# A change to a kernel

A Trainium2 kernel in Tile for eight cores. Each change is traced through the code before it is run; then its result is given, and at the end why.

## The inputs

From the reference program:

~~~python
kernel_name = 'mk_adaln_ffn_d1_seqx_r4_2280d0'
~~~

The reference program's inputs, by name, type and shape, before any split over the cores:

~~~text
x: bfloat16 [64, 64, 512]
cond_2048: bfloat16 [64, 512]
L0_cond_coupling: bfloat16 [512, 512]
L0_cond_bias: bfloat16 [512]
L0_ffn_gate_w: bfloat16 [8, 512]
L0_ffn_gate_bias: bfloat16 [8]
L0_ffn_shared_gw: bfloat16 [1408, 512]
L0_ffn_shared_dw: bfloat16 [512, 704]
L0_ffn_up_w: bfloat16 [8, 704, 512]
L0_ffn_down_w: bfloat16 [8, 512, 352]
~~~

## The kernel

This version passes the check below.

~~~python
import numpy as np
import concourse.bass as bass
from concourse import mybir
from concourse.masks import make_identity
F32 = mybir.dt.float32
BF = mybir.dt.bfloat16
U32 = mybir.dt.uint32
AF = mybir.ActivationFunctionType
OP = mybir.AluOpType
ET = mybir.EngineType
H, EPS, ALPHA, BETA, CL = 0.01, 0.08, 0.7, 0.8, 20.0
SHIFT = ALPHA / BETA
T = 64
GROUPS = [16, 16, 16, 12, 4]
ALL = [list(range(8))]
CS = [H / 2, H / 2, H, H / 6]
def linear_forms():
    e = np.eye(6)
    d, p, q, q2, q3, q4 = e
    a1, a2 = H / 2 * EPS, H * EPS
    p2 = p + a1 * (q - BETA * p)
    p3 = p + a1 * (q2 - BETA * p2)
    p4 = p + a2 * (q3 - BETA * p3)
    g1 = H / 2 * (d - p)
    d2 = q + H / 2 * (d - p2)
    d3 = q + H * (d - p3)
    en = (q2 + 2 * q3 - q) / 3 + H / 6 * (d - p4)
    pn = (p2 + 2 * p3 + p4 - p) / 3 + a2 / 6 * (q4 - BETA * p4)
    return np.stack([g1, d2, d3, en, pn])
LF = linear_forms()
KU = [-c / 3 for c in CS]
KV = [CS[0] + 1.0, CS[1], CS[2], CS[3] + 1.0 / 3]
def input_shard_spec():
    c = ("core_a", "core_b", "hbm")
    return {"x": (c, None, None), "cond_2048": (c, None)}
class Tasks:
    def __init__(self):
        self.q = {"pe": [], "act": [], "dve": [], "pool": []}
        self.now = 0
    def add(self, eng, cost, fn, deps=()):
        t = {"cost": cost, "fn": fn, "deps": list(deps), "at": None}
        self.q[eng].append(t)
        return t
    def run(self, eng, budget):
        Q = self.q[eng]
        while Q and Q[0]["cost"] <= budget and all(d["at"] is not None and d["at"] < self.now for d in Q[0]["deps"]):
            t = Q.pop(0)
            t["fn"]()
            t["at"] = self.now
            budget -= t["cost"]
    def flush(self):
        while any(self.q.values()):
            self.now += 1
            for e in ("pe", "act", "dve", "pool"):
                self.run(e, 2000)
def kernel(tc, ins, outs):
    nc = tc.nc
    V, S, G, PE = nc.vector, nc.scalar, nc.gpsimd, nc.tensor
    x, cond, out = ins["x"], ins["cond_2048"], outs[0]
    with tc.sbuf_pool(name="const", bufs=1) as cp, tc.sbuf_pool(name="wk", bufs=3) as wk, \
         tc.sbuf_pool(name="fw", bufs=4) as fw, tc.sbuf_pool(name="grp", bufs=2) as gp, \
         tc.psum_pool(name="ps", bufs=1) as pp, tc.psum_pool(name="gu", bufs=3) as pgu, \
         tc.psum_pool(name="acc", bufs=1) as pacc, tc.psum_pool(name="misc", bufs=1) as pm:
        CT = cp.tile([128, 4, 512], BF, name="CT")
        nc.sync.dma_start_transpose(out=CT[:], in_=ins["L0_cond_coupling"][:, :])
        XT = cp.tile([128, 4, 512], BF, name="XT")
        nc.sync.dma_start_transpose(out=XT[:], in_=x[:, :, :].rearrange("b t n -> (b t) n"))
        cb = cp.tile([8, 512], BF, name="cb")
        nc.scalar.dma_start(out=cb[:], in_=cond[:, :])
        bb = cp.tile([4, 128], BF, name="bb")
        nc.scalar.dma_start(out=bb[:], in_=ins["L0_cond_bias"].rearrange("(a b) -> a b", b=128))
        gwb = cp.tile([8, 512], BF, name="gwb")
        nc.scalar.dma_start(out=gwb[:], in_=ins["L0_ffn_gate_w"][:, :])
        gbias = cp.tile([128, 8], BF, name="gbias")
        nc.gpsimd.dma_start(out=gbias[:], in_=ins["L0_ffn_gate_bias"].rearrange("(o e) -> o e", o=1).to_broadcast([128, 8]))
        SGT = cp.tile([128, 4, 1408], BF, name="SGT")
        nc.sync.dma_start_transpose(out=SGT[:], in_=ins["L0_ffn_shared_gw"][:, :])
        SDT = cp.tile([128, 6, 512], BF, name="SDT")
        for j in range(5):
            nc.sync.dma_start_transpose(out=SDT[:, j:j + 1, :], in_=ins["L0_ffn_shared_dw"][:, j * 128:j * 128 + 128])
        UPT = [cp.tile([128, 4, 704], BF, name=f"UPT{e}") for e in range(8)]
        DNT = [cp.tile([128, 3, 512], BF, name=f"DNT{e}") for e in range(8)]
        for e in range(8):
            nc.sync.dma_start_transpose(out=UPT[e][:], in_=ins["L0_ffn_up_w"][e, :, :])
            for j in range(2):
                nc.sync.dma_start_transpose(out=DNT[e][:, j:j + 1, :], in_=ins["L0_ffn_down_w"][e, :, j * 128:j * 128 + 128])
        identf = cp.tile([128, 128], F32, name="identf")
        make_identity(nc, identf[:])
        identb = cp.tile([128, 128], BF, name="identb")
        V.tensor_copy(identb[:], identf[:])
        rag = cp.tile([128, 8, 4, 96], BF, name="rag")
        for e in range(8):
            nc.scalar.dma_start(out=rag[:, e, :, :], in_=ins["L0_ffn_down_w"][e, :, 256:352].rearrange("(a p) h -> p a h", p=128))
        rags = cp.tile([128, 4, 64], BF, name="rags")
        nc.scalar.dma_start(out=rags[:], in_=ins["L0_ffn_shared_dw"][:, 640:704].rearrange("(a p) h -> p a h", p=128))
        cbf = cp.tile([8, 512], F32, name="cbf")
        V.tensor_copy(cbf[:], cb[:])
        bbf = cp.tile([4, 128], F32, name="bbf")
        V.tensor_copy(bbf[:], bb[:])
        gwf = cp.tile([8, 512], F32, name="gwf")
        V.tensor_copy(gwf[:], gwb[:])
        gbf = cp.tile([128, 8], F32, name="gbf")
        V.tensor_copy(gbf[:], gbias[:])
        mps = pm.tile([128, 512], F32, name="mps")
        for k in range(4):
            PE.transpose(mps[:, k * 8:k * 8 + 8], cbf[:, k * 128:(k + 1) * 128], identf[:8, :8])
        PE.transpose(mps[:, 32:36], bbf[:, :], identf[:4, :4])
        for k in range(4):
            PE.transpose(mps[:, 64 + k * 8:72 + k * 8], gwf[:, k * 128:(k + 1) * 128], identf[:8, :8])
        qraw0 = cp.tile([128, 4, 8], F32, name="qraw0")
        V.tensor_copy(qraw0[:], mps[:, 0:32].rearrange("p (a b) -> p a b", a=4))
        p0 = cp.tile([128, 32], F32, name="p0")
        V.tensor_scalar(p0[:], mps[:, 0:32], -SHIFT, None, OP.add)
        biasS = cp.tile([128, 4], F32, name="biasS")
        V.tensor_scalar(biasS[:], mps[:, 32:36], -SHIFT, None, OP.add)
        GWT = cp.tile([128, 4, 8], F32, name="GWT")
        V.tensor_copy(GWT[:], mps[:, 64:96].rearrange("p (a b) -> p a b", a=4))
        Q3 = [cp.tile([128, 4, 8, 4], F32, name=f"Q3_{i}") for i in range(6)]
        for t_ in Q3:
            V.memset(t_[:], 0.0)
        DL = [cp.tile([128, 4, 32, 4], F32, name=f"DL{i}") for i in range(2)]
        for t_ in DL:
            G.memset(t_[:], 0.0)
            for s in range(4):
                G.memset(t_[:, s, :, 0:1], KU[s])
                G.memset(t_[:, s, :, 2:3], KV[s])
        DD = cp.tile([128, T, 4, 32], F32, name="DD")
        for s in range(4):
            for k in range(4):
                eng = (V, G)[k % 2]
                eng.tensor_scalar(DD[:, :, s, k * 8:k * 8 + 8].rearrange("p t b -> p b t"), XT[:, k, :].rearrange("p (b t) -> p b t", t=T),
                                  biasS[:, k:k + 1], float(LF[s, 0]), OP.add, OP.mult)
        iota8i = cp.tile([128, 8], mybir.dt.int32, name="iota8i")
        G.iota(iota8i[:], pattern=[[1, 8]], base=0, channel_multiplier=0)
        iota8 = cp.tile([128, 8], F32, name="iota8")
        V.tensor_copy(iota8[:], iota8i[:])
        every_out = out[:, :, :].rearrange("(r b) t n -> t b r n", b=8)
        TK = Tasks()
        def weight_tasks():
            for e in range(9):
                psr = {}
                w = 96 if e < 8 else 64
                def tr(e=e, psr=psr, w=w):
                    psr["t"] = pm.tile([128, 512], BF, name="mps")
                    for a in range(4):
                        src = rag[:, e, a, :] if e < 8 else rags[:, a, :]
                        PE.transpose(psr["t"][:w, a * 128:(a + 1) * 128], src, identb[:])
                def ev(lo, e=e, psr=psr, w=w):
                    dst = DNT[e][:w, 2, lo:lo + 256] if e < 8 else SDT[:w, 5, lo:lo + 256]
                    S.activation(dst, psr["t"][:w, lo:lo + 256], AF.Copy)
                a_ = TK.add("pe", 250, tr, [prev_ev] if e else [])
                TK.add("act", 310, lambda f=ev: f(0), [a_])
                prev_ev = TK.add("act", 310, lambda f=ev: f(256), [a_])
            return prev_ev
        def ffn(t0, ts, QF):
            n = ts * 8
            L = {}
            xn = gp.tile([128, 512], BF, name="xn")
            for i in range(ts):
                nc.sync.dma_start(out=xn[i * 8:i * 8 + 8, :], in_=x[:, t0 + i, :])
            QB = gp.tile([128, 4, 128], BF, name="QB")
            for c in range(2):
                tqb = TK.add("act", 310, lambda c=c: S.activation(QB[:, 2 * c:2 * c + 2, :n], QF[:, 2 * c:2 * c + 2, :n], AF.Copy))
            def tl(nm, shape, dt=F32):
                L[nm] = gp.tile(shape, dt, name=nm)
                return L[nm]
            def gate():
                L["lg"] = pm.tile([128, 512], F32, name="mps")
                for k in range(4):
                    PE.matmul(L["lg"][:n, 0:8], QF[:, k, :n], GWT[:, k, :], start=(k == 0), stop=(k == 3))
            def gact():
                S.activation(tl("lt", [128, 8])[:n], L["lg"][:n, 0:8], AF.Tanh, scale=0.5)
                S.activation(tl("ls", [128, 8])[:n], L["lg"][:n, 0:8], AF.Silu)
                S.activation(tl("lg_", [128, 8])[:n], L["lg"][:n, 0:8], AF.Copy)
            steps = [
                ("pool", lambda: G.tensor_scalar(tl("lm", [128, 8])[:n], L["lg_"][:n], -1.0, 0.0, OP.min, OP.add)),
                ("pool", lambda: G.tensor_scalar(tl("mk", [128, 8])[:n], L["lg_"][:n], -1.0, 0.0, OP.is_lt, OP.add)),
                ("pool", lambda: G.tensor_scalar(tl("s1", [128, 8])[:n], L["lt"][:n], 0.5, 0.5, OP.mult, OP.add)),
                ("dve", lambda: V.reciprocal(tl("lr", [128, 8])[:n], L["lm"][:n])),
                ("pool", lambda: G.tensor_tensor(tl("s2", [128, 8])[:n], L["ls"][:n], L["lr"][:n], OP.mult)),
                ("pool", lambda: G.tensor_tensor(tl("s3", [128, 8])[:n], L["s2"][:n], L["s1"][:n], OP.subtract)),
                ("pool", lambda: G.tensor_tensor(tl("s4", [128, 8])[:n], L["s3"][:n], L["mk"][:n], OP.mult)),
                ("pool", lambda: G.tensor_tensor(tl("sc", [128, 8])[:n], L["s4"][:n], L["s1"][:n], OP.add)),
                ("pool", lambda: G.tensor_tensor(tl("sb", [128, 8])[:n], L["sc"][:n], gbf[:n], OP.add)),
                ("dve", lambda: V.max(tl("mx", [128, 8])[:n], L["sb"][:n])),
                ("dve", lambda: V.max_index(tl("mi", [128, 8], U32)[:n], L["mx"][:n], L["sb"][:n])),
                ("dve", lambda: V.tensor_copy(tl("mif", [128, 2])[:n], L["mi"][:n, 0:2])),
                ("dve", lambda: V.scalar_tensor_tensor(tl("o1", [128, 8])[:n], iota8[:n], L["mif"][:n, 0:1], L["sc"][:n], OP.is_equal, OP.mult)),
                ("dve", lambda: V.scalar_tensor_tensor(tl("o2", [128, 8])[:n], iota8[:n], L["mif"][:n, 1:2], L["sc"][:n], OP.is_equal, OP.mult)),
                ("pool", lambda: G.tensor_tensor(tl("ws", [128, 8])[:n], L["o1"][:n], L["o2"][:n], OP.add)),
                ("dve", lambda: V.reduce_sum(tl("wsum", [128, 1])[:n], L["ws"][:n], axis=mybir.AxisListType.X)),
                ("dve", lambda: V.reciprocal(tl("wr", [128, 1])[:n], L["wsum"][:n])),
                ("dve", lambda: V.tensor_scalar(tl("we", [128, 8], BF)[:n], L["ws"][:n], L["wr"][:n, 0:1], None, OP.mult)),
            ]
            tg0 = TK.add("pe", 400, gate, [tqb] + ([self_prev["misc"]] if self_prev["misc"] else []))
            tga = TK.add("act", 300, gact, [tg0])
            prev, peng = tga, "act"
            for eng, f in steps:
                t_ = TK.add(eng, 75 if eng == "dve" else 150, f, [prev] if eng != peng else [])
                prev, peng = t_, eng
            tl("WE", [128, 8, 128], BF)
            tcp = prev
            for hf in range(2):
                def wmm(hf=hf):
                    L["wps"] = pm.tile([128, 512], F32, name="mps")
                    for e in range(4):
                        ee = hf * 4 + e
                        PE.matmul(L["wps"][:, e * 128:e * 128 + n], L["we"][:n, ee:ee + 1].to_broadcast([n, 128]), identb[:n, :n], start=True, stop=True)
                tm_ = TK.add("pe", 220, wmm, [tcp])
                for e2 in range(2):
                    def wcp(hf=hf, e2=e2):
                        S.activation(L["WE"][:, hf * 4 + e2 * 2:hf * 4 + e2 * 2 + 2, :n],
                                     L["wps"][:].rearrange("p (a b) -> p a b", a=4)[:, e2 * 2:e2 * 2 + 2, :n], AF.Copy)
                    tcp = TK.add("act", 310, wcp, [tm_])
            self_prev["misc"] = tcp
            tWE = tcp
            jobs = []
            for j in range(6):
                w = 128 if j < 5 else 64
                jobs.append((SGT, 704 + j * 128, j * 128, w, SDT[:w, j, :], None))
            for e in range(8):
                for j in range(3):
                    w = 128 if j < 2 else 96
                    jobs.append((UPT[e], j * 128, 352 + j * 128, w, DNT[e][:w, j, :], e))
            nj = len(jobs)
            st = [dict() for _ in jobs]
            dn_t = []
            def down_task(i, W, w, dn, e):
                def down():
                    if i == 0:
                        L["acc"] = pacc.tile([128, 512], F32, name="acc")
                    if i == 0:
                        PE.matmul(L["acc"][:n, :], identb[:n, :n], xn[:n, :], start=True, stop=False)
                    PE.matmul(L["acc"][:n, :], st[i]["h"][:w, :n], dn, start=False, stop=(i == nj - 1))
                deps = [st[i]["th"]]
                if i == 0 and self_prev["acc"]:
                    deps.append(self_prev["acc"])
                st[i]["td"] = TK.add("pe", 264, down, deps)
            LAG = 3
            for i, (W, go, uo, w, dn, e) in enumerate(jobs):
                d0 = [tqb]
                hist = self_prev["h"]
                if len(hist) >= 3:
                    d0.append(hist[-3])
                def mmp(hf, k0, i=i, W=W, os=(go, uo), w=w):
                    if hf == 0 and k0 == 0:
                        st[i]["gu"] = pgu.tile([128, 2, 128], F32, name="gu")
                    o = os[hf]
                    for k in range(k0, k0 + 2):
                        PE.matmul(st[i]["gu"][:w, hf, :n], W[:, k, o:o + w], QB[:, k, :n], start=(k == 0), stop=(k == 3))
                for hf in range(2):
                    for k0 in (0, 2):
                        t2 = TK.add("pe", 132, lambda hf=hf, k0=k0, f=mmp: f(hf, k0), d0)
                def act(i=i, w=w):
                    st[i]["sg"] = fw.tile([128, 128], BF, name="sg")
                    S.activation(st[i]["sg"][:w, :n], st[i]["gu"][:w, 0, :n], AF.Silu)
                t3 = TK.add("act", 160, act, [t2])
                half = [(0, n)] if n <= 64 else [(0, 64), (64, n)]
                def hmul(lo, hi, i=i, w=w):
                    if lo == 0:
                        st[i]["h"] = fw.tile([128, 128], BF, name="h")
                    V.tensor_tensor(st[i]["h"][:w, lo:hi], st[i]["sg"][:w, lo:hi], st[i]["gu"][:w, 1, lo:hi], OP.mult)
                for lo, hi in half:
                    t4 = TK.add("dve", 135, lambda lo=lo, hi=hi, f=hmul: f(lo, hi), [t3])
                self_prev["h"].append(t4)
                st[i]["th"] = t4
                if e is not None:
                    def wmul(i=i, w=w, e=e):
                        h2 = fw.tile([128, 128], BF, name="h2")
                        G.tensor_tensor(h2[:w, :n], st[i]["h"][:w, :n], L["WE"][:w, e, :n], OP.mult)
                        st[i]["h"] = h2
                    st[i]["th"] = TK.add("pool", 383, wmul, [t4, tWE])
                if i >= LAG:
                    down_task(i - LAG, *[jobs[i - LAG][a] for a in (0, 3, 4, 5)])
            for i in range(nj - LAG, nj):
                down_task(i, *[jobs[i][a] for a in (0, 3, 4, 5)])
            last = st[nj - 1]["td"]
            res = tl("res", [128, 512], BF)
            for c in range(2):
                lastd = TK.add("act", 270, lambda c=c: S.activation(res[:n, c * 256:(c + 1) * 256], L["acc"][:n, c * 256:(c + 1) * 256], AF.Copy), [last])
            self_prev["acc"] = lastd
            def send():
                every = gp.tile([128, 8, 512], BF, name="every")
                with tc.collective(replica_groups=ALL, shared_outs=[every[:n]], sems=1) as cc:
                    (recv,) = cc.sems
                    inc = cc.remote_dma_broadcast_einops(every[:n], res[:n], remote_sem=recv, repeat="R p f -> S p R f")
                    cc.wait_inc(recv, inc, acquire=[every[:n]])
                for i in range(ts):
                    nc.sync.dma_start(out=every_out[t0 + i], in_=every[i * 8:i * 8 + 8, :, :])
            TK.add("pool", 300, send, [lastd])
        self_prev = {"misc": None, "acc": None, "h": []}
        CH = [(0, 1), (1, 2), (2, 4)]
        with tc.manual_schedule(engines={ET.PE, ET.Activation, ET.DVE, ET.Pool}):
            self_prev["misc"] = weight_tasks()
            q3 = Q3[0]
            for c in range(3):
                V.tensor_copy(q3[:, :, :, c + 1], qraw0[:])
            qi = 1
            par = 0
            D = DL[0]
            def sc(nm, src, c):
                t_ = wk.tile([128, 32], F32, name=nm)
                S.activation(t_[:], src, AF.Copy, scale=float(c))
                return t_
            def add(nm, a, b):
                t_ = wk.tile([128, 32], F32, name=nm)
                G.tensor_tensor(t_[:], a, b, OP.add)
                return t_
            def vec(q3_):
                return q3_[:, :, :, 1].rearrange("p a b -> p (a b)")
            def gam1(D, t, p):
                V.scalar_tensor_tensor(D[:, 0, :, 3], p[:], float(LF[0, 1]), DD[:, t, 0, :], OP.mult, OP.add)
            p = p0
            gam1(D, 0, p)
            g2 = add("gm2", sc("g2", p[:], LF[1, 1])[:], DD[:, 0, 1, :])
            thsrc = qraw0
            t0 = 0
            first = True
            for ts in GROUPS:
                QF = gp.tile([128, 4, 128], F32, name="QF", bufs=3)
                for t in range(t0, t0 + ts):
                    for s in range(4):
                        TK.now += 1
                        th = []
                        for lo, hi in CH:
                            th_ = wk.tile([128, hi - lo, 8], BF, name=f"th{lo}")
                            src = thsrc[:, lo:hi, :] if s == 0 else q3[:, lo:hi, :, 1]
                            S.activation(th_[:], src, AF.Tanh)
                            th += [th_[:, i, :] for i in range(hi - lo)]
                        qv = vec(q3)
                        if s == 0:
                            if t > 0:
                                S.activation(QFp[:, :, qcol:qcol + 8], q3[:, :, :, 1], AF.Copy)
                            g3 = sc("g3", p[:], LF[2, 1])
                            g4 = sc("g4", p[:], LF[3, 1])
                            aq = sc("aq", qv, LF[3, 2])
                        elif s == 1:
                            x1 = sc("x1", qv, LF[2, 3])
                            x2 = sc("x2", qv, LF[3, 3])
                            pc = sc("pc", p[:], LF[4, 1])
                            cq = sc("cq", vec(qbase), LF[4, 2])
                        elif s == 2:
                            y1 = sc("y1", qv, LF[3, 4])
                            y2 = sc("y2", qv, LF[4, 4])
                            x3 = sc("x3", vec(q3prev), LF[4, 3])
                        TK.run("act", (170, 170, 310, 310)[s])
                        if s == 3:
                            pacc_ = wk.tile([128, 32], F32, name="pac")
                            V.scalar_tensor_tensor(pacc_[:], qv, float(LF[4, 5]), P2[:], OP.mult, OP.add)
                        As = wk.tile([128, 4, 8, 4], F32, name="As")
                        Af, qf = (a.rearrange("p a b c -> p (a b c)") for a in (As[:], q3[:]))
                        dfl = D[:, s, :, :].rearrange("p a b -> p (a b)")
                        if s == 0:
                            V.tensor_tensor_scan(Af[:, 0:64], qf[:, 0:64], dfl[:, 0:64], 0.0, OP.mult, OP.add)
                            V.tensor_tensor_scan(Af[:, 64:128], qf[:, 64:128], dfl[:, 64:128], 0.0, OP.mult, OP.add)
                            V.scalar_tensor_tensor(D[:, 1, :, 3], qv, float(LF[1, 2]), g2[:], OP.mult, OP.add)
                        else:
                            V.tensor_tensor_scan(Af[:], qf[:], dfl[:], 0.0, OP.mult, OP.add)
                            if s < 3:
                                TK.run("dve", 170)
                        if s == 0:
                            t3 = add("t3", add("gm3", g3[:], DD[:, t, 2, :])[:], qv)
                            e0 = add("e0", add("gm4", g4[:], DD[:, t, 3, :])[:], aq[:])
                            qbase = q3
                        elif s == 1:
                            G.tensor_tensor(D[:, 2, :, 3], t3[:], x1[:], OP.add)
                            e1 = add("e1", e0[:], x2[:])
                            P0 = add("P0", pc[:], cq[:])
                        elif s == 2:
                            G.tensor_tensor(D[:, 3, :, 3], e1[:], y1[:], OP.add)
                            P2 = add("P2", add("P1", P0[:], x3[:])[:], y2[:])
                        else:
                            pn = wk.tile([128, 32], F32, name="pn")
                            G.tensor_scalar(pn[:], pacc_[:], CL - SHIFT, -CL - SHIFT, OP.min, OP.max)
                            p = pn
                            if t + 1 < T:
                                Dn = DL[(t + 1) % 2]
                                gam1(Dn, t + 1, p)
                                g2 = add("gm2", sc("g2", p[:], LF[1, 1])[:], DD[:, t + 1, 1, :])
                        q3prev = q3
                        if s:
                            TK.run("pool", 390)
                        icw = [pp.tile([128, 4, hi - lo, 8], F32, name=f"ic{lo}") for lo, hi in CH]
                        ic = [a[:, 0, :, :] for a in icw]
                        def dst(m):
                            return icw[m][:, :, 0, :] if m < 2 else icw[2][:, :, m - 2, :]
                        def mm(m, k):
                            PE.matmul(dst(m), CT[:, k, m * 128:(m + 1) * 128], th[k].unsqueeze(1).to_broadcast([128, 4, 8]), start=(k == 0 and m != 3), stop=(k == 3), skip_group_check=True)
                        for k in range(2):
                            for m in range(4):
                                mm(m, k)
                        for m in range(4):
                            for k in (2, 3):
                                mm(m, k)
                        TK.run("pe", 490)
                        if s < 3:
                            qn = Q3[qi % 6]
                            qi += 1
                            for i, (lo, hi) in enumerate(CH):
                                w = (hi - lo) * 8
                                icf = ic[i].rearrange("p a b -> p (a b)")
                                V.scalar_tensor_tensor(qn[:, lo:hi, :, 1:4].rearrange("p a b c -> p (a b) c"),
                                                       icf.unsqueeze(2).to_broadcast([128, w, 3]), CS[s],
                                                       As[:, lo:hi, :, 3].rearrange("p a b -> p (a b)").unsqueeze(2).to_broadcast([128, w, 3]), OP.mult, OP.add)
                            q3 = qn
                        else:
                            qraw = wk.tile([128, 4, 8], F32, name="qraw")
                            for i, (lo, hi) in enumerate(CH):
                                V.scalar_tensor_tensor(qraw[:, lo:hi, :], ic[i], CS[s], As[:, lo:hi, :, 3], OP.mult, OP.add)
                            qn = Q3[qi % 6]
                            qi += 1
                            for lo, hi in ((0, 2), (2, 4)):
                                V.tensor_scalar(qn[:, lo:hi, :, 1:4].rearrange("p a b c -> p (a b) c"),
                                                qraw[:, lo:hi, :].rearrange("p a b -> p (a b)").unsqueeze(2).to_broadcast([128, 16, 3]), CL, -CL, OP.min, OP.max)
                            q3 = qn
                            thsrc = qraw
                            QFp, qcol = QF, (t - t0) * 8
                            if t + 1 < T:
                                D = Dn
                        TK.run("dve", 140)
                if t == T - 1:
                    S.activation(QFp[:, :, qcol:qcol + 8], q3[:, :, :, 1], AF.Copy)
                TK.now += 1
                print("TASKS", t0, {k: (len(v), sum(a["cost"] for a in v)) for k, v in TK.q.items()}, flush=True)
                pend = (t0, ts, QF)
                t0 += ts
                if t == T - 1:
                    ffn(*pend)
                else:
                    ffn(*pend)
            TK.flush()
~~~

## The check

Each version is built for the chip and then run in the instruction-level simulator with its race detector on. The run must end, and the outputs must be finite and agree with the reference within bounds. A version can fail by a data race, a semaphore race, a deadlock, NaN or inf, wrong values, a read of memory that it has not written, or a refusal by the build. The simulator fills memory that was never written with NaN and refuses most reads of bytes that still belong to an earlier tile. Tile gives a tile its slot at its first write; tiles of one tag take their slots in the order in which the code first writes them, while other ready work may be reordered; a deadlock over slots is found when the kernel is built.

## Change 1, to the kernel above

~~~diff
--- before.py
+++ after.py
@@ -37,17 +37,24 @@
     def __init__(self):
         self.q = {"pe": [], "act": [], "dve": [], "pool": []}
         self.now = 0
-    def add(self, eng, cost, fn, deps=()):
-        t = {"cost": cost, "fn": fn, "deps": list(deps), "at": None}
+    def add(self, eng, cost, fn, deps=(), after=()):
+        t = {"cost": cost, "fn": fn, "deps": list(deps), "after": list(after), "at": None}
         self.q[eng].append(t)
         return t
+    def ready(self, t):
+        return all(d["at"] is not None and d["at"] < self.now for d in t["deps"]) and all(d["at"] is not None for d in t["after"])
     def run(self, eng, budget):
         Q = self.q[eng]
-        while Q and Q[0]["cost"] <= budget and all(d["at"] is not None and d["at"] < self.now for d in Q[0]["deps"]):
-            t = Q.pop(0)
-            t["fn"]()
-            t["at"] = self.now
-            budget -= t["cost"]
+        i = 0
+        while i < min(len(Q), 12):
+            if Q[i]["cost"] <= budget and self.ready(Q[i]):
+                t = Q.pop(i)
+                t["fn"]()
+                t["at"] = self.now
+                budget -= t["cost"]
+                i = 0
+            else:
+                i += 1
     def flush(self):
         while any(self.q.values()):
             self.now += 1
@@ -194,26 +201,6 @@
             ]
             tg0 = TK.add("pe", 400, gate, [tqb] + ([self_prev["misc"]] if self_prev["misc"] else []))
             tga = TK.add("act", 300, gact, [tg0])
-            prev, peng = tga, "act"
-            for eng, f in steps:
-                t_ = TK.add(eng, 75 if eng == "dve" else 150, f, [prev] if eng != peng else [])
-                prev, peng = t_, eng
-            tl("WE", [128, 8, 128], BF)
-            tcp = prev
-            for hf in range(2):
-                def wmm(hf=hf):
-                    L["wps"] = pm.tile([128, 512], F32, name="mps")
-                    for e in range(4):
-                        ee = hf * 4 + e
-                        PE.matmul(L["wps"][:, e * 128:e * 128 + n], L["we"][:n, ee:ee + 1].to_broadcast([n, 128]), identb[:n, :n], start=True, stop=True)
-                tm_ = TK.add("pe", 220, wmm, [tcp])
-                for e2 in range(2):
-                    def wcp(hf=hf, e2=e2):
-                        S.activation(L["WE"][:, hf * 4 + e2 * 2:hf * 4 + e2 * 2 + 2, :n],
-                                     L["wps"][:].rearrange("p (a b) -> p a b", a=4)[:, e2 * 2:e2 * 2 + 2, :n], AF.Copy)
-                    tcp = TK.add("act", 310, wcp, [tm_])
-            self_prev["misc"] = tcp
-            tWE = tcp
             jobs = []
             for j in range(6):
                 w = 128 if j < 5 else 64
@@ -235,9 +222,33 @@
                 deps = [st[i]["th"]]
                 if i == 0 and self_prev["acc"]:
                     deps.append(self_prev["acc"])
-                st[i]["td"] = TK.add("pe", 264, down, deps)
+                st[i]["td"] = TK.add("pe", 264, down, deps, [st[i - 1]["td"]] if i else [])
+            rt = {}
+            def routing():
+                prev, peng = tga, "act"
+                for eng, f in steps:
+                    t_ = TK.add(eng, 75 if eng == "dve" else 150, f, [prev] if eng != peng else [], [prev] if eng == peng else [])
+                    prev, peng = t_, eng
+                tl("WE", [128, 8, 128], BF)
+                tcp = prev
+                for hf in range(2):
+                    def wmm(hf=hf):
+                        L["wps"] = pm.tile([128, 512], F32, name="mps")
+                        for e in range(4):
+                            ee = hf * 4 + e
+                            PE.matmul(L["wps"][:, e * 128:e * 128 + n], L["we"][:n, ee:ee + 1].to_broadcast([n, 128]), identb[:n, :n], start=True, stop=True)
+                    tm_ = TK.add("pe", 220, wmm, [tcp])
+                    for e2 in range(2):
+                        def wcp(hf=hf, e2=e2):
+                            S.activation(L["WE"][:, hf * 4 + e2 * 2:hf * 4 + e2 * 2 + 2, :n],
+                                         L["wps"][:].rearrange("p (a b) -> p a b", a=4)[:, e2 * 2:e2 * 2 + 2, :n], AF.Copy)
+                        tcp = TK.add("act", 310, wcp, [tm_])
+                self_prev["misc"] = tcp
+                rt["tWE"] = tcp
             LAG = 3
             for i, (W, go, uo, w, dn, e) in enumerate(jobs):
+                if i == 2:
+                    routing()
                 d0 = [tqb]
                 hist = self_prev["h"]
                 if len(hist) >= 3:
@@ -248,20 +259,22 @@
                     o = os[hf]
                     for k in range(k0, k0 + 2):
                         PE.matmul(st[i]["gu"][:w, hf, :n], W[:, k, o:o + w], QB[:, k, :n], start=(k == 0), stop=(k == 3))
+                t2 = None
                 for hf in range(2):
                     for k0 in (0, 2):
-                        t2 = TK.add("pe", 132, lambda hf=hf, k0=k0, f=mmp: f(hf, k0), d0)
+                        t2 = TK.add("pe", 132, lambda hf=hf, k0=k0, f=mmp: f(hf, k0), d0, [t2] if t2 else ([self_prev["gu"]] if self_prev["gu"] else []))
+                self_prev["gu"] = t2
                 def act(i=i, w=w):
                     st[i]["sg"] = fw.tile([128, 128], BF, name="sg")
                     S.activation(st[i]["sg"][:w, :n], st[i]["gu"][:w, 0, :n], AF.Silu)
                 t3 = TK.add("act", 160, act, [t2])
-                half = [(0, n)] if n <= 64 else [(0, 64), (64, n)]
+                half = [(0, n)]
                 def hmul(lo, hi, i=i, w=w):
                     if lo == 0:
                         st[i]["h"] = fw.tile([128, 128], BF, name="h")
                     V.tensor_tensor(st[i]["h"][:w, lo:hi], st[i]["sg"][:w, lo:hi], st[i]["gu"][:w, 1, lo:hi], OP.mult)
                 for lo, hi in half:
-                    t4 = TK.add("dve", 135, lambda lo=lo, hi=hi, f=hmul: f(lo, hi), [t3])
+                    t4 = TK.add("dve", 200, lambda lo=lo, hi=hi, f=hmul: f(lo, hi), [t3])
                 self_prev["h"].append(t4)
                 st[i]["th"] = t4
                 if e is not None:
@@ -269,7 +282,7 @@
                         h2 = fw.tile([128, 128], BF, name="h2")
                         G.tensor_tensor(h2[:w, :n], st[i]["h"][:w, :n], L["WE"][:w, e, :n], OP.mult)
                         st[i]["h"] = h2
-                    st[i]["th"] = TK.add("pool", 383, wmul, [t4, tWE])
+                    st[i]["th"] = TK.add("pool", 383, wmul, [t4, rt["tWE"]])
                 if i >= LAG:
                     down_task(i - LAG, *[jobs[i - LAG][a] for a in (0, 3, 4, 5)])
             for i in range(nj - LAG, nj):
@@ -288,7 +301,7 @@
                 for i in range(ts):
                     nc.sync.dma_start(out=every_out[t0 + i], in_=every[i * 8:i * 8 + 8, :, :])
             TK.add("pool", 300, send, [lastd])
-        self_prev = {"misc": None, "acc": None, "h": []}
+        self_prev = {"misc": None, "acc": None, "h": [], "gu": None}
         CH = [(0, 1), (1, 2), (2, 4)]
         with tc.manual_schedule(engines={ET.PE, ET.Activation, ET.DVE, ET.Pool}):
             self_prev["misc"] = weight_tasks()
@@ -311,8 +324,6 @@
             def gam1(D, t, p):
                 V.scalar_tensor_tensor(D[:, 0, :, 3], p[:], float(LF[0, 1]), DD[:, t, 0, :], OP.mult, OP.add)
             p = p0
-            gam1(D, 0, p)
-            g2 = add("gm2", sc("g2", p[:], LF[1, 1])[:], DD[:, 0, 1, :])
             thsrc = qraw0
             t0 = 0
             first = True
@@ -331,55 +342,51 @@
                         if s == 0:
                             if t > 0:
                                 S.activation(QFp[:, :, qcol:qcol + 8], q3[:, :, :, 1], AF.Copy)
+                            g2 = sc("g2", p[:], LF[1, 1])
                             g3 = sc("g3", p[:], LF[2, 1])
-                            g4 = sc("g4", p[:], LF[3, 1])
-                            aq = sc("aq", qv, LF[3, 2])
+                            cq = sc("cq", qv, LF[4, 2])
                         elif s == 1:
                             x1 = sc("x1", qv, LF[2, 3])
-                            x2 = sc("x2", qv, LF[3, 3])
+                            aq = sc("aq", vec(qbase), LF[3, 2])
+                            g4 = sc("g4", p[:], LF[3, 1])
                             pc = sc("pc", p[:], LF[4, 1])
-                            cq = sc("cq", vec(qbase), LF[4, 2])
                         elif s == 2:
+                            x2 = sc("x2", vec(q3prev), LF[3, 3])
                             y1 = sc("y1", qv, LF[3, 4])
+                            x3 = sc("x3", vec(q3prev), LF[4, 3])
                             y2 = sc("y2", qv, LF[4, 4])
-                            x3 = sc("x3", vec(q3prev), LF[4, 3])
-                        TK.run("act", (170, 170, 310, 310)[s])
+                        TK.run("act", (170, 170, 170, 550)[s])
+                        if s == 0:
+                            gam1(D, t, p)
+                        elif s == 1:
+                            V.scalar_tensor_tensor(D[:, 1, :, 3], vec(qbase), float(LF[1, 2]), gm2[:], OP.mult, OP.add)
+                        As = wk.tile([128, 4, 8, 4], F32, name="As")
+                        Af, qf = (a.rearrange("p a b c -> p (a b c)") for a in (As[:], q3[:]))
+                        dfl = D[:, s, :, :].rearrange("p a b -> p (a b)")
+                        for lo in (0, 64):
+                            V.tensor_tensor_scan(Af[:, lo:lo + 64], qf[:, lo:lo + 64], dfl[:, lo:lo + 64], 0.0, OP.mult, OP.add)
                         if s == 3:
                             pacc_ = wk.tile([128, 32], F32, name="pac")
                             V.scalar_tensor_tensor(pacc_[:], qv, float(LF[4, 5]), P2[:], OP.mult, OP.add)
-                        As = wk.tile([128, 4, 8, 4], F32, name="As")
-                        Af, qf = (a.rearrange("p a b c -> p (a b c)") for a in (As[:], q3[:]))
-                        dfl = D[:, s, :, :].rearrange("p a b -> p (a b)")
+                        TK.run("dve", (0, 205, 205, 205)[s])
                         if s == 0:
-                            V.tensor_tensor_scan(Af[:, 0:64], qf[:, 0:64], dfl[:, 0:64], 0.0, OP.mult, OP.add)
-                            V.tensor_tensor_scan(Af[:, 64:128], qf[:, 64:128], dfl[:, 64:128], 0.0, OP.mult, OP.add)
-                            V.scalar_tensor_tensor(D[:, 1, :, 3], qv, float(LF[1, 2]), g2[:], OP.mult, OP.add)
-                        else:
-                            V.tensor_tensor_scan(Af[:], qf[:], dfl[:], 0.0, OP.mult, OP.add)
-                            if s < 3:
-                                TK.run("dve", 170)
-                        if s == 0:
+                            gm2 = add("gm2", g2[:], DD[:, t, 1, :])
                             t3 = add("t3", add("gm3", g3[:], DD[:, t, 2, :])[:], qv)
-                            e0 = add("e0", add("gm4", g4[:], DD[:, t, 3, :])[:], aq[:])
                             qbase = q3
                         elif s == 1:
                             G.tensor_tensor(D[:, 2, :, 3], t3[:], x1[:], OP.add)
-                            e1 = add("e1", e0[:], x2[:])
+                            e0 = add("e0", add("gm4", g4[:], DD[:, t, 3, :])[:], aq[:])
                             P0 = add("P0", pc[:], cq[:])
                         elif s == 2:
+                            e1 = add("e1", e0[:], x2[:])
                             G.tensor_tensor(D[:, 3, :, 3], e1[:], y1[:], OP.add)
                             P2 = add("P2", add("P1", P0[:], x3[:])[:], y2[:])
                         else:
                             pn = wk.tile([128, 32], F32, name="pn")
                             G.tensor_scalar(pn[:], pacc_[:], CL - SHIFT, -CL - SHIFT, OP.min, OP.max)
                             p = pn
-                            if t + 1 < T:
-                                Dn = DL[(t + 1) % 2]
-                                gam1(Dn, t + 1, p)
-                                g2 = add("gm2", sc("g2", p[:], LF[1, 1])[:], DD[:, t + 1, 1, :])
                         q3prev = q3
-                        if s:
-                            TK.run("pool", 390)
+                        TK.run("pool", (390, 0, 160, 550)[s])
                         icw = [pp.tile([128, 4, hi - lo, 8], F32, name=f"ic{lo}") for lo, hi in CH]
                         ic = [a[:, 0, :, :] for a in icw]
                         def dst(m):
@@ -415,9 +422,7 @@
                             q3 = qn
                             thsrc = qraw
                             QFp, qcol = QF, (t - t0) * 8
-                            if t + 1 < T:
-                                D = Dn
-                        TK.run("dve", 140)
+                            D = DL[(t + 1) % 2]
                 if t == T - 1:
                     S.activation(QFp[:, :, qcol:qcol + 8], q3[:, :, :, 1], AF.Copy)
                 TK.now += 1
~~~

### Trace

**Step 1. The hunks in order.**
- `Tasks.add` gains `after`. `run` scans a window of 12 queued tasks and takes any that is ready and fits the budget; before, only the queue head could run.
- The routing code leaves its place after `gact`. It returns as `routing()`, called at `i == 2` of the job loop, with same-engine `after` links. It touches tags `mps`, `WE` and the small `gp` tags.
- `down` gets `after` on the previous `down` (PSUM tag `acc`, bufs 1).
- The `gu` matmuls are chained by `after` and `self_prev["gu"]` (tag `gu`, bufs 3).
- `hmul` becomes one task of cost 200; `wmul` depends on `rt["tWE"]`.
- The initial `gam1`/`g2` go. Several `sc`/`add` calls change stage. Scans are always split in two halves.
- Budgets become act (170,170,170,550), dve (0,205,205,205), pool (390,0,160,550). The last `TK.run("dve", 140)` is removed, and `D` flips every step.

**Step 2. The moved recurrence terms: are values or names missing?**
At s=0, `g2`, `g3` and `cq` are made from `p` and `qv`; `gam1(D, t, p)` writes `D[:,0,:,3]` before the scan reads row 0. `gm2` is assigned at s=0 and read at s=1 in the write of `D[:,1,:,3]`, ahead of that scan. `qbase` is set at s=0. At s=1 `q3prev` becomes stage 1's q3, so `x2 = sc("x2", vec(q3prev), LF[3,3])` at s=2 reads the values the old code read at s=1. `e0` is formed at s=1, `e1` at s=2 before `D[:,3,:,3]`. At t=63 `D = DL[0]` is set and never used again. Every new name has its writer first, and the operands are SBUF tiles on ACT, DVE and Pool.

**Step 3. `mps`, one slot: can reordering overlap two owners?**
`tr(e)` needs the second `ev` of e-1. The two `ev` tasks have equal cost and the same dependency, so the head-first scan keeps their order. `gate` needs `misc`; `wmm` needs the last routing step, which follows `gact`; the second `wmm` needs the second `wcp`; the next group's gate needs the last `wcp`. All owners stay ordered.

**Step 4. `gu`, three slots, and `sg`, four.**
The first matmul of job i has `hist[-3]`, the `hmul` of job i-3, strictly earlier, and the `after` chain fixes tile order. `act(i+4)` follows the matmuls of job i+4, so `sg(i+4)` is written only after `hmul(i)` was emitted. Both hold.

**Step 5. `h`, four slots: what keeps `hmul(i+4)` behind the reader of `h(i)`?**
`h` is `fw.tile(..., name="h")`, bufs 4, first written by `hmul`. For jobs 6 and up its reader is `wmul(i)`, which has deps `[t4, rt["tWE"]]`. `hmul(i+4)` needs only `act(i+4)`, hence `gu(i+4)`, hence `hmul(i+1)`. No dependency on `wmul(i)` exists. Previously the head-only queue supplied it: on PE the two `wmm` tasks stood before all job matmuls, and `down(i-3)` stood before the matmuls of job i+1. A blocked head stopped the rest. The window scan now steps over a blocked `wmm` or `down`. The question is whether `hmul(10)` is really emitted before `wmul(6)`.

**Step 6. The first group's schedule by hand.**
ACT tasks of 310 fit only at s=3 (550), one per time step. The 18 weight `ev` tasks therefore take t=0 to 17: `tr(0)` at t=0, its `ev` at t=0 and 1, `tr(1)` at t=2, and so on. `ffn` for group 0 is queued after t=15. The two `QB` copies land at t=18 and 19. At t=20 s=0 PE runs `gate` (400 of 490); from s=1 it runs three matmul tasks (396) a stage. `gact` (300) runs at t=20 s=3.

Routing, with pool (390,0,160,550): `lm`, `mk` at t=21 s0, `s1` at s2, DVE `lr` at s3; `s2`, `s3` at t=22 s0, `s4` at s2, `sc`, `sb` at s3; DVE `mx`, `mi` at t=23 s1, `mif`, `o1` at s2, `o2` at s3; `ws` at t=24 s0; `wsum`, `wr` at s1, `we` at s2. `wmm` 0 runs at t=24 s3. Its `wcp` tasks (310) go at t=25 s3 and t=26 s3, `wmm` 1 at t=27 s0, its `wcp` tasks at t=27 s3 and t=28 s3. So `tWE` is at t=28 s3 and `wmul(6)` no earlier than t=29 s0.

**Step 7. The jobs in the meantime.**
DVE fits one `hmul` (200 of 205) at s=1, 2, 3, unless a 75-cost routing step went first. At most nine blocked routing tasks sit in the DVE window of 12, so three `hmul` tasks stay visible. ACT runs one `act` (160) per stage, and at s=3 one beside a 310 copy. PE has about 12 matmul units a time step, four per job, plus 264 for each shared `down`. From t=20 to t=22 about five to seven `hmul` tasks go out; t=23 and t=24 s1, s2 go to routing. From t=24 s3 to t=28 s3 there are 13 `hmul` places. `hmul(10)`, the eleventh, needs about four to six of them and falls around t=26, about three time steps before `wmul(6)`. The margin is wide enough that a slip of several stages does not alter it. The PE window does not stop this: two `wmm` and a few `down` tasks leave room for later matmuls.

**Step 8. Is emission out of order harmless, as the reader is on another engine?**
`hmul(10)` needs the slot of `h(6)`, which is free only when `wmul(6)` has read it. Under `manual_schedule` the four engines keep code order. The Trainium skill's PSUM page says ScalarE, VectorE and GpSimdE queues are strict FIFO. So DVE stands at `hmul(10)` and none of its later instructions run, among them the scans and the `qn` writes of the same and following stages. `wmul(6)` is emitted on Pool no earlier than t=29 s0, because its task waits for `rt["tWE"]`. Ahead of it in Pool's order stand the `pn` instructions of t=27 and t=28, which read `pacc_`, written by DVE after `hmul(10)`. The ring closes: DVE `hmul(10)` → Pool `wmul(6)` → Pool `pn` → DVE `pacc_` write → DVE `hmul(10)`.

**Step 9. Remaining places.**
`acc` order holds by the `down` chain and `self_prev["acc"]`. `rt["tWE"]` is set at i=2 and first read at i=6. The scan halves start at 0 and 64, where column 0 of each group of four in `q3` is the zero from memset, so the split restarts nothing that mattered.

**Step 10. Weighing.**
The recurrence arithmetic, `mps`, `gu` and `sg` close. The `h` slots do not: four slots, with a producer that runs past a consumer held back by routing, and the wait runs in a ring through the recurrence. A slot cycle of this kind is found while building, before any value is compared. Forecast: deadlock over the `h` slots at build.

Verdict before the run: it deadlocks (chance of passing: 6 in 100).

### Result

The version deadlocked.

~~~text
concourse.bass_interp.DeadlockException: Deadlock detected!
Tile xn_12251 (needed by I-12252, InstDMACopy from kernel.py::167) is waiting for a slot of tag 'xn' (without tag= or offset=, a tile's tag is its name) of pool 'grp' (bufs=2); all of that tag's slots are held by xn_6403, xn_9750.
Tile h_5264 (needed by I-5265, InstTensorTensor from kernel.py::275) is waiting for a slot of tag 'h' (without tag= or offset=, a tile's tag is its name) of pool 'fw' (bufs=4); all of that tag's slots are held by h_4995, h_5048, h_5098, h_5208.
If the tiles on a line above must be live at the same time, raise bufs= for their tag or give some of them another tag.
Core 0, ins I-5299, InstTensorScalarPtr from kernel.py::409 deadlocked waiting for instruction I-5265, InstTensorTensor from kernel.py::275 to start in instruction I-5299
Core 0, ins I-5300, InstTensorScalarPtr from kernel.py::409 deadlocked waiting for instruction I-5299, InstTensorScalarPtr from kernel.py::409 to start in instruction I-5300
Core 0, ins I-5301, InstTensorScalarPtr from kernel.py::409 deadlocked waiting for instruction I-5300, InstTensorScalarPtr from kernel.py::409 to start in instruction I-5301
Core 0, ins I-5303, InstActivation from kernel.py::339 deadlocked waiting for instruction I-5299, InstTensorScalarPtr from kernel.py::409 to complete in instruction I-5303
Core 0, ins I-5305, InstActivation from kernel.py::339 deadlocked waiting for instruction I-5300, InstTensorScalarPtr from kernel.py::409 to complete in instruction I-5305
Core 0, ins I-5305, InstActivation from kernel.py::339 deadlocked waiting for instruction I-5303, InstActivation from kernel.py::339 to start in instruction I-5305
Core 0, ins I-5307, InstActivation from kernel.py::339 deadlocked waiting for instruction I-5305, InstActivation from kernel.py::339 to start in instruction I-5307
[cut]
~~~

## Why change 1 failed

Another version passed the same check. Against the failing version:

~~~diff
--- before.py
+++ after.py
@@ -268,13 +268,12 @@
                     st[i]["sg"] = fw.tile([128, 128], BF, name="sg")
                     S.activation(st[i]["sg"][:w, :n], st[i]["gu"][:w, 0, :n], AF.Silu)
                 t3 = TK.add("act", 160, act, [t2])
-                half = [(0, n)]
                 def hmul(lo, hi, i=i, w=w):
                     if lo == 0:
                         st[i]["h"] = fw.tile([128, 128], BF, name="h")
                     V.tensor_tensor(st[i]["h"][:w, lo:hi], st[i]["sg"][:w, lo:hi], st[i]["gu"][:w, 1, lo:hi], OP.mult)
-                for lo, hi in half:
-                    t4 = TK.add("dve", 200, lambda lo=lo, hi=hi, f=hmul: f(lo, hi), [t3])
+                hs, h2s = self_prev["hc"], self_prev["h2c"]
+                t4 = TK.add("dve", 200, lambda f=hmul: f(0, n), [t3], [hs[-4]()] if len(hs) >= 4 else [])
                 self_prev["h"].append(t4)
                 st[i]["th"] = t4
                 if e is not None:
@@ -282,7 +281,11 @@
                         h2 = fw.tile([128, 128], BF, name="h2")
                         G.tensor_tensor(h2[:w, :n], st[i]["h"][:w, :n], L["WE"][:w, e, :n], OP.mult)
                         st[i]["h"] = h2
-                    st[i]["th"] = TK.add("pool", 383, wmul, [t4, rt["tWE"]])
+                    st[i]["th"] = tw = TK.add("pool", 383, wmul, [t4, rt["tWE"]], [h2s[-4]()] if len(h2s) >= 4 else [])
+                    h2s.append(lambda i=i: st[i]["td"])
+                    hs.append(lambda tw=tw: tw)
+                else:
+                    hs.append(lambda i=i: st[i]["td"])
                 if i >= LAG:
                     down_task(i - LAG, *[jobs[i - LAG][a] for a in (0, 3, 4, 5)])
             for i in range(nj - LAG, nj):
@@ -301,7 +304,7 @@
                 for i in range(ts):
                     nc.sync.dma_start(out=every_out[t0 + i], in_=every[i * 8:i * 8 + 8, :, :])
             TK.add("pool", 300, send, [lastd])
-        self_prev = {"misc": None, "acc": None, "h": [], "gu": None}
+        self_prev = {"misc": None, "acc": None, "h": [], "gu": None, "hc": [], "h2c": []}
         CH = [(0, 1), (1, 2), (2, 4)]
         with tc.manual_schedule(engines={ET.PE, ET.Activation, ET.DVE, ET.Pool}):
             self_prev["misc"] = weight_tasks()
~~~

The fault is slot reuse of tag `h` (pool `fw`, `bufs=4`). The new `run` takes any ready task among the first 12, so later job matmuls pass the blocked `wmm` and `down` tasks. `hmul(i+4)` needs only `act(i+4)`, and through `gu` only `hmul(i+1)`. Nothing ties it to `wmul(i)`, which needs `rt["tWE"]`.

By hand count, five `hmul` are emitted by t=22, `hmul(5)` at t=24 s=3, jobs 6 to 8 at t=25 and jobs 9 and 10 at t=26 s=1 and s=2. `wmul(6)` comes at t=29 s=0. So h_4995, h_5048, h_5098 and h_5208 are likely jobs 6 to 9 and h_5264 job 10; their id spacing fits.

I-5265 stalls DVE. The `qn` writes I-5299 to I-5301 wait behind it, and the `Tanh` I-5303 waits on I-5299. On Pool the next `pn` waits for `pacc_`, which stands on DVE behind I-5265, and so `wmul(6)`, later in Pool's code order, cannot be reached. The xn line looks like a consequence.

The deciding rule comes from the code and the message: under `manual_schedule` the listed engines keep code order, and a slot frees only after its tile's last access, here its reader. In the kernel before the change, head-only queues kept every job behind `wmm` and earlier `down` tasks.

The repair's `[hs[-4]()]` holds `hmul` until the consumer four back has been emitted; `[h2s[-4]()]` does the same for `h2`. It is a cure.

On a chip. The build stops while the instructions are being ordered, so no program exists and nothing reaches a chip.

The trace in hindsight. The forecast was right, for the right cause. Step 5 decided it by asking what keeps `hmul(i+4)` behind `wmul(i)`; Steps 6 to 8 followed it to the ring.

One count is looser than the code allows. Step 7 has "five to seven `hmul` tasks go out" from t=20 to t=22. It is exactly five: t=21 s=1 and s=2, since `lr` takes s=3, and t=22 s=1, s=2 and s=3. That fixes `hmul(10)` at t=26 s=2, agreeing with Step 7's "around t=26" and the printed id spacing.

The other slot counts hold, including t=28 s=3 for `tWE`, but Step 6's three matmul tasks a stage from s=1 is a ceiling: at t=21 s=1 PE runs none, because job 3 waits for `hmul(0)`. The four-slot tag `h2` was not examined, though the repair guards it too. The result settles Step 8's doubt about emission order. Step 8 is wrong in one detail: the scans of the same stage are emitted before `TK.run("dve", ...)`, so they stand ahead of `hmul(10)`; only that stage's `qn` writes and the DVE work of the following stages stand behind it.

To carry over. When a task queue's head-only dispatch is replaced by a window that skips blocked tasks, check for every rotating tag that the task writing slot i+bufs depends on the reader of slot i, because queue order no longer supplies that link.
